# A change to a kernel

A Trainium2 kernel in raw Bass. Each change is traced through the code before it is run; then its result is given, and at the end why.

## The inputs

From the reference program:

~~~python
kernel_name = 'mk_adaln_attn_ffn_d1_seqx_r8_b8c92d'
~~~

The reference program's inputs, by name, type and shape:

~~~text
x: float32 [128, 32, 512]
cond_128: float32 [128, 128]
fside_S_0: float32 [32]
L0_cond_W0: float32 [128, 128]
L0_cond_b0: float32 [128]
L0_cond_W1: float32 [128, 128]
L0_cond_b1: float32 [128]
L0_cond_W2: float32 [128, 8]
L0_cond_b2: float32 [8]
L0_cond_weight: float32 [8, 32, 32, 1]
L0_cond_bias_k: float32 [8, 32]
L0_attn_in_proj_w: float32 [10304, 512]
L0_attn_conv_weight: float32 [6144, 4]
L0_attn_conv_bias: float32 [6144]
L0_attn_dt_bias: float32 [64]
L0_attn_A_log: float32 [64]
L0_attn_D: float32 [64]
L0_attn_norm_weight: float32 [4096]
L0_attn_out_proj_w: float32 [512, 4096]
L0_cond2_weight: float32 [32, 8, 9]
L0_cond2_c_weight: float32 [32, 128]
L0_ffn_qweight: int32 [8, 512, 16]
L0_ffn_lut4: float32 [512, 16]
L0_ffn_lut8: float32 [512, 256]
L0_ffn_bias: float32 [512]
~~~

## The kernel

This version passes the check below. Parts that the changes do not touch are left out, as marked.

~~~python
from contextlib import ExitStack
import concourse.bass as bass
from concourse import mybir
F32 = mybir.dt.float32
F32R = mybir.dt.float32r
I32 = mybir.dt.int32
U8 = mybir.dt.uint8
ALU = mybir.AluOpType
ACT = mybir.ActivationFunctionType
AX = mybir.AxisListType
ds = bass.ds
P = 128
NB, L, DM = 128, 32, 512
TOK = NB * L
BLK = 512
NBLK = TOK // BLK
TT = BLK // P
BT = P // L
KC = DM // P
H, HP, NS, G = 64, 64, 128, 8
INNER = H * HP
GN = G * NS
CONV = INNER + 2 * GN
HG = H // G
GI = INNER // G
CT = GI // P
TAPS = 4
EPS = 1e-5
NEXP = 8
NCODE = 256
OT = DM // P
NIT = G * NBLK
NW4, NW8 = 15, 17
NLOW = 16
# ... lines 35 to 43 left out
LOGA_CAP = 85.0
PASSES = ((0, 0), (0, 1), (1, 0))
NCV = 2 + CT
NPJ_ALL = NCV + CT
NWC = NCV + CT + KC
SEGB = TT * HG * L // 512
NSTAGE = 4
PREP = 8
NLD, NLD2 = 10, 4
TOP = 163808
LINE = 512
NEARLY = 9
RAW_AT = TOP - 4 * (TOK + 2 * TT * DM)
WT_BYTES = 4 * NPJ_ALL * 2 * DM
HT_BYTES = 4 * 2 * KC * BLK
# ... lines 59 to 63 left out
PROJ_BANK = (0, 1, 2, 0, 1, 2, 0, 1, 2, 0)
class Shared:
    pass
class Places:
    def __init__(self, nc, at, end):
        self.nc, self.at, self.end = nc, at, end
    def take(self, name, shape, dt=F32):
        self.at = (self.at + 31) // 32 * 32
        t = self.nc.alloc_sbuf_tensor_at(name, shape, dt, offset=self.at)
        size = {F32: 4, F32R: 4, I32: 4, U8: 1}[dt]
        for n in shape[1:]:
            size *= n
        self.at += size
        assert self.at <= self.end, name
        return t
    def skip_to_line_of(self, partner):
        self.at = (self.at + 31) // 32 * 32
        self.at += (partner - self.at) % LINE
        return self.at
# ... lines 83 to 88 left out
def weight_rows(a, n, g):
    if n >= NPJ_ALL:
        return a["L0_attn_out_proj_w"].rearrange("(m r) i -> r m i", r=R)[n - NPJ_ALL, :, ds(g * GI, GI)]
    first = ([2 * INNER + g * NS, 2 * INNER + GN + g * NS] + [INNER + g * GI + c * P for c in range(CT)]
             + [g * GI + c * P for c in range(CT)])
    return a["L0_attn_in_proj_w"][ds(first[n], P), :]
def mix_part(nc, a, sh, ctx):
    def sem(name):
        return ctx.enter_context(nc.semaphore(name))
    sb = Places(nc, sh.stage_at, sh.wot_at).take
    cond = sb("cond", [NB, 128])
    cond_t = sb("cond_t", [128, NB])
    cw = sb("cw", [L, 128])
    cw_t = sb("cw_t", [128, L])
    w0 = sb("w0", [128, 128])
    w1 = sb("w1", [128, 128])
    b0 = sb("b0", [128, 1])
    b1 = sb("b1", [128, 1])
    w2 = sb("w2", [128, NEXP])
    b2 = sb("b2", [NB, NEXP])
    bias_k = sb("bias_k", [NEXP, L])
    side = sb("side", [NB, L])
    h1 = sb("h1", [128, NB])
    h2 = sb("h2", [128, NB])
    logit = sb("logit", [NB, NEXP])
    nmax = sb("nmax", [NB, 1])
    esum = sb("esum", [NB, 1])
    erec = sb("erec", [NB, 1])
    att = sb("att", [NB, NEXP])
    att_t = sb("att_t", [NEXP, NB])
# ... lines 119 to 134 stand in the diff
    wdt_t = over_dtx.take("wdt_t", [P, 2, KC, H], F32R)
    ones_row = over_dtx.take("ones_row", [2, P], F32R)
    lut4 = over_dtx.take("lut4", [P, OT, NLOW])
    alog = over_dtx.take("alog", [P, H])
    dtb = over_dtx.take("dtb", [H, 1])
    byte_ones = over_dtx.take("byte_ones", [P, 4], U8)
    qw = Places(nc, sh.cbm_at, sh.cbm_at + 4 * TT * P).take("qw", [P, OT, 8, 16], I32)
    wdt = Places(nc, sh.segr_at + 12 * DM, sh.segr_at + 16 * DM).take("wdt", [H, DM])
    aggb_row = Places(nc, sh.acc_at, sh.acc_at + 16 * BLK).take("aggb_row", [2, 4 * BLK], F32R)
    p_mlp, p_wdt = sh.bank[4:6]
    p_h = sh.bank[2:4] + sh.bank[0:2]
# ... lines 146 to 155 stand in the diff
    s_act = sem("s1_act")
    s_dve = sem("s1_dve")
    s_rt = sem("s1_roundtrip")
    s_row = [sem(f"s1_bias_row{n}") for n in range(3)]
    s_rawin = [sem(f"s1_raw{n}") for n in range(NWC)]
# ... lines 161 to 166 stand in the diff
    s_lo = sem("s1_lo")
    s_hst = [sem(f"s1_hst{u}") for u in range(2)]
    s_dtp = sem("s1_dtp")
    s_dtabs = sem("s1_dtabs")
# ... lines 171 to 173 left out
    s_dt = sem("s1_dt")
    s_neg = sem("s1_neg")
    s_bits = sem("s1_bits")
    s_lutx = sem("s1_lutx")
    s_w4 = sem("s1_w4")
    s_plane = sem("s1_plane")
    sh.s_mixed = s_lo
    sh.s_turned = s_wps
# ... lines 182 to 190 stand in the diff
        k = n - NPJ_ALL
        return sh.wot[:, 0, :, k * P:(k + 1) * P], sh.bank[TURN[n]][:, :].rearrange("p (c d) -> p c d", c=CT)
    def low_of(n):
        if n < NPJ_ALL:
# ... lines 195 to 231 stand in the diff
                sp.wait_ge(s_hp, KC * (j + 1))
                load_x(block_at(j + 2), u)
            if j == 1:
                lo = block_at(4)
                sp.dma_start(aggb_row[:, 0:2 * BLK].bitcast(F32), rows[:, lo * BLK:(lo + 2) * BLK]).then_inc(s_row[1], 16)
            if j == 3:
                for place in (6, 7):
                    lo = block_at(place)
# ... lines 240 to 250 stand in the diff
            sp.wait_ge(s_hst[u], 16 * (NBLK // 2) + 16)
        sp.wait_ge(s_rt, 48)
    def gpsimd_part(pool):
        pool.memset(sh.ident[:, :], 0.0).then_inc(s_const, 1)
        pool.wait_ge(s_const, 1)
# ... lines 256 to 273 stand in the diff
            sel.append((0, [[L, BT], [1, L]], -1) if tri == "le" else (-1, [[-L, BT], [-1, L]], 1))
            for base, pat, cm in sel:
                pool.affine_select(out=v, in_=v, compare_op=ALU.is_ge, fill=0.0, base=base, pattern=pat,
                                   channel_multiplier=cm).then_inc(s_const, 1)
                n += 1
                pool.wait_ge(s_const, n)
        pool.memset(sh.neg_half[:, :], -0.5).then_inc(s_const, 1)
        pool.memset(sh.ones[:, :], 1.0).then_inc(s_const, 1)
        pool.memset(byte_ones[:, :], 1).then_inc(s_const, 1)
    def tensor_part(pe):
        def turn(n):
            pe.wait_ge(s_rawin[n], 16)
            if TURN_AFTER[n]:
                if TURN_AFTER[n] > NPJ_ALL:
                    pe.wait_ge(sh.s_wot, 16 * (TURN_AFTER[n] - NPJ_ALL))
                else:
                    pe.wait_ge(sh.s_wt[TURN_AFTER[n] - 1], 16)
# ... lines 291 to 338 stand in the diff
            if j > 1:
                pe.wait_ge(s_dtev, j - 1)
            for n, (l, r) in enumerate(PASSES):
                for k in range(KC):
                    ins = pe.matmul(p_dt[u][0:H, :], wdt_t[:, l, k, :], ht[u][:, r, k, :],
                                    start=(n == 0 and k == 0), stop=(n == 2 and k == KC - 1))
# ... lines 345 to 350 stand in the diff
                for t in range(TT):
# ... lines 352 to 371 stand in the diff
                    pe.wait_ge(s_row[2], 32)
                for k in (0, 1):
                    bias_row(j, k)
                for k in (0, 1):
# ... lines 376 to 379 left out
                for k in (2, 3):
                    mix_chunk(j, k)
                turn_dt(jj - 1)
            pe.wait_ge(s_x[1], 16 * jj + 16)
            for k in (0, 1):
# ... lines 385 to 414 stand in the diff
            act.wait_ge(s_wps, n + 1)
# ... lines 416 to 442 stand in the diff
        def softplus_log(jj):
            act.wait_ge(s_dtT, jj + 1)
            if jj:
                act.wait_ge(s_dt, jj)
            act.activation(sp_e[:, :], p_dtT[jj % 2][:, :], ACT.Abs).then_inc(s_dtabs, 1)
            act.wait_ge(s_dtabs, jj + 1)
            act.activation(sp_e[:, :], sp_e[:, :], ACT.Exp, scale=-1.0).then_inc(s_dtexp, 1)
            act.wait_ge(s_dtexp, 2 * jj + 1)
            act.activation(sp_e[:, :], sp_e[:, :], ACT.Ln, bias=1.0).then_inc(s_dtexp, 1)
        def high(j, k):
            if k == 0:
# ... lines 454 to 459 stand in the diff
            high(j, 1)
            if jj:
                evict_dt(j - 1)
            high(j, 2)
            high(j, 3)
# ... lines 465 to 488 stand in the diff
        WORDS = OT * DM // 4
        def take_bits():
            v = bit_words.rearrange("p (n t w s) -> p n t w s", n=8, t=OT, s=8)
            for s in range(8):
                ins = dve.tensor_scalar(v[:, :, :, :, s], qw[:, :, :, :].rearrange("p t n w -> p n t w"), s,
                                        byte_ones[:, :].bitcast(I32), ALU.logical_shift_right, ALU.bitwise_and)
            ins.then_inc(s_bits, 1)
        dve.sem_inc(s_lo, KC)
# ... lines 497 to 502 stand in the diff
        dve.tensor_reduce(nmax[:, :], logit[:, :], axis=AX.X, op=ALU.max, negate=True).then_inc(s_dve, 1)
        dve.wait_ge(s_act, 3)
        dve.reciprocal(erec[:, :], esum[:, :]).then_inc(s_dve, 1)
        dve.wait_ge(s_dve, 5)
        dve.tensor_scalar(att[:, :], att[:, :], erec[:, :], None, ALU.mult).then_inc(s_dve, 1)
# ... lines 508 to 514 stand in the diff
        dve.wait_ge(s_dve, 8)
        dve.tensor_tensor(aggb[:, 1, :], p_mlp[:, 208:208 + L], aggb[:, 0, :].bitcast(F32), ALU.subtract).then_inc(s_dve, 1)
        def weight_low(n):
            dve.wait_ge(s_whi, n + 1)
            (dst, ready), (hi, src) = low_of(n), high_of(n)
            dve.tensor_tensor(dst, src, hi.bitcast(F32), ALU.subtract).then_inc(ready, 16)
        for n in range(3):
            weight_low(n)
        dve.wait_ge(s_pe, 8)
        for u in range(2):
# ... lines 525 to 546 stand in the diff
        def join_high_bits():
            for b in (5, 6, 7):
                plane = bit_words[:, b * WORDS:(b + 1) * WORDS]
                ins = dve.tensor_scalar(plane, plane, b - 4, None, ALU.logical_shift_left)
            ins.then_inc(s_bits, 1)
            dve.wait_ge(s_bits, 4)
            for b in (4, 6):
                plane = bit_words[:, b * WORDS:(b + 1) * WORDS]
                ins = dve.tensor_tensor(plane, plane, bit_words[:, (b + 1) * WORDS:(b + 2) * WORDS], ALU.bitwise_or)
            ins.then_inc(s_bits, 1)
# ... lines 557 to 566 stand in the diff
            dve.wait_ge(s_dtexp, 2 * jj + 2)
            half = TT * H
            for u in range(2):
                slot = TT * block_at(2 * jj + u)
                ins = dve.scalar_tensor_tensor(sh.dt[:, slot:slot + TT, :].rearrange("p t h -> p (t h)"),
# ... lines 572 to 578 stand in the diff
                dve.tensor_scalar(dst.bitcast(I32), sh.mask0[:, jj, :], lut4[:, jj, 2 * n + 1:2 * n + 2].bitcast(I32),
                                  lut4[:, jj, 2 * n:2 * n + 1].bitcast(I32), ALU.bitwise_and, ALU.bitwise_xor).then_inc(s_w4, 1)
            def join(b, dst, src, done):
                if jj == 0:
# ... lines 583 to 628 stand in the diff
        dve.wait_ge(s_neg, 4)
        dve.wait_ge(s_dt, NBLK // 2)
    return sync_part, gpsimd_part, tensor_part, scalar_part, vector_part
def attend_part(nc, a, sh, ctx):
    def sem(name):
        return ctx.enter_context(nc.semaphore(name))
    place = Places(nc, next_place(nc), RAW_AT)
    sb = place.take
    sh.stage_at = place.at
    stage = [sb(f"stage{n}", [P, DM]) for n in range(NSTAGE)]
    wt, ht, acc = sh.wt, sh.ht, sh.acc
    sh.wot_at = place.at
    wot = sb("wot", [P, 2, CT, DM], F32R)
    sh.wnext_at = place.at
# ... lines 643 to 653 left out
    warm = sb("warm", [P, 1])
    gy_at = sh.gy_at = place.skip_to_line_of(sh.wot_at)
    gy = sb("gy", [P, CT, 2, BLK], F32R)
    sh.segr_at = place.skip_to_line_of(sh.mask_gtr_at)
    segr = sb("segr", [P, 2, TT * HG, L], F32R)
    decay = y[:, CT // 2:, :].rearrange("p c n -> p (c n)").rearrange("p (t h l) -> p t h l", t=TT, h=HG)
    sh.cbm_at = place.at
    cbm = sb("cbm", [P, TT, P])
    sh.cbm_flat = cbm[:, :, :].rearrange("p t n -> p (t n)")
    sh.dtx_at = place.at
# ... lines 664 to 666 left out
    sh.stage, sh.wot = stage, wot
    sh.acc_at = TOP + WT_BYTES + HT_BYTES
# ... lines 669 to 675 left out
    s_wt = [sem(f"s2_wt{n}") for n in range(NCV + CT)]
    s_wot = sem("s2_wot")
    sh.s_wt, sh.s_wot = s_wt, s_wot
# ... lines 679 to 694 left out
    s_exp = sem("s2_exp")
# ... lines 696 to 715 left out
    cw = a["L0_attn_conv_weight"]
# ... lines 717 to 719 left out
    def load_conv_params(g, queue):
        for lo, n, c0 in ((0, 1, INNER + g * NS), (1, 1, INNER + GN + g * NS), (2, CT, g * GI)):
            queue.dma_start(cvw[:, lo:lo + n, :], cw[ds(c0, n * P), :].rearrange("(c p) k -> p c k", p=P)).then_inc(s_cvp, 16)
            queue.dma_start(cvb[:, lo:lo + n], cb[ds(c0, n * P), :].rearrange("(c p) o -> p (c o)", p=P)).then_inc(s_cvp, 16)
    def first_params(sp):
        sp.sem_inc(s_accst, 16)
        sp.sem_inc(s_ht, 16)
        load_conv_params(0, sp)
        load_d_norm(0, sp)
    sh.first_params = first_params
# ... lines 730 to 733 left out
    def sync_part(sp):
# ... lines 735 to 743 left out
        def step(g, j, last, first=False):
# ... lines 745 to 747 left out
            turn = j == NBLK - 1 and not last
# ... lines 749 to 810 left out
    def gpsimd_part(pool):
# ... lines 812 to 821 left out
        for s in range(R):
            rows = slice(s * L, (s + 1) * L)
# ... lines 824 to 945 left out
    def scalar_part(act):
        def attend(g, j, prepare, first=False):
# ... lines 948 to 954 left out
            def high(c):
                act.wait_ge(s_u, CT * it + c + 1)
                act.activation(gy[:, c, 0, :], z[:, c, :], ACT.Copy).then_inc(s_uhi, 1)
                act.activation(y[:, c, :], y[:, c, :], ACT.Square).then_inc(s_sq, 1)
# ... lines 959 to 998 left out
    def vector_part(dve):
        lut8 = sh.lut8[:, :, :].rearrange("p t c -> p (t c)").bitcast(I32)
        la, lb, lc, ld = (x[:, :] for x in leaf)
        def attend(wt_tile, gl, j, prepare, first=False):
# ... lines 1003 to 1006 left out
            def pair(n, dst, done):
# ... lines 1008 to 1033 left out
            for n in range(NCV):
# ... lines 1035 to 1037 left out
                for k in range(1, TAPS):
                    src = bank[PROJ_BANK[n]][:, :].rearrange("p (b l) -> p b l", l=L)[:, :, 0:L - k]
                    dst = xc[:, n, :].rearrange("p (b l) -> p b l", l=L)[:, :, k:L]
# ... lines 1041 to 1148 left out
def mix_and_attend(nc, a, sh):
    with ExitStack() as ctx:
        sh.bank = sh.p_cv + [ctx.enter_context(nc.psum_tensor(f"bank{n}", [P, 512], F32)) for n in range(2, 8)]
# ... lines 1152 to 1155 left out
        with nc.Block() as block:
            @block.sync
            def _(sp):
# ... lines 1159 to 1161 left out
            def _(pool):
# ... lines 1163 to 1166 left out
            def _(pe):
# ... lines 1168 to 1171 left out
            def _(act):
# ... lines 1173 to 1176 left out
            def _(dve):
# ... lines 1178 to 1186 left out
def stage3(nc, a, sh, out):
    with ExitStack() as ctx:
        def sb(name, shape, dt=F32):
            return ctx.enter_context(nc.sbuf_tensor(name, shape, dt))
        def sem(name):
            return ctx.enter_context(nc.semaphore(name))
        w4, ctxb, bias, cbq = sh.w4_nat, sh.ctx_all, sh.bias, sh.cbq
# ... lines 1194 to 1197 left out
        xb = sb("x2b", [P, TT, DM])
# ... lines 1199 to 1235 left out
        with nc.Block() as block:
# ... lines 1237 to 1240 left out
            def _(sp):
# ... lines 1242 to 1273 left out
            def _(pool):
# ... lines 1275 to 1298 left out
            def _(pe):
# ... lines 1300 to 1342 left out
            def _(act):
# ... lines 1344 to 1347 left out
                def tile(j, t):
                    act.wait_ge(s_x3, TT * j + t + 3)
                    act.wait_ge(s_y, TT * j + t + 1)
                    act.activation(x3t[:, 0, t, :, :], x3[t % 2][:, :, :], ACT.Copy).then_inc(s_x3hi, 1)
# ... lines 1352 to 1363 left out
            def _(dve):
# ... lines 1365 to 1369 left out
                def weights_low(q):
                    for r in range(R):
                        dve.wait_ge(s_whi, R * q + r + 1)
                        dve.tensor_tensor(wq[:, q, 1, r, :], p_tr[R * q + r][:, :], wq[:, q, 0, r, :].bitcast(F32), ALU.subtract).then_inc(s_wlo, 1)
                dve.wait_ge(s_par, 32)
                def context(jj, u, t):
                    dve.wait_ge(s_cv, no(jj, u, t) + 1)
                    dve.wait_ge(s_x3lo, no(jj, u, t) + 1)
                    dve.tensor_tensor(x3[t % 2][:, :, :].rearrange("p r (b o) -> p r b o", o=L),
                                      p_cv[t % 2][:, :].rearrange("p (b r o) -> p r b o", r=R, o=L),
                                      ctxb[:, ds(no(jj, u, t) * P, P)].rearrange("p (b o) -> p b o", o=L).unsqueeze(1).to_broadcast([P, R, BT, L]),
                                      ALU.add).then_inc(s_x3, 1)
                def norm(jj, u, t):
                    dve.wait_ge(s_sq, no(jj, u, t) + 1)
                    dve.wait_ge(s_hot, 2 * no(jj, u, t) + 2)
                    dve.tensor_reduce(sqs[t % 2][:, :], sq[t % 2][:, :, :].rearrange("p r n -> p n r"), axis=AX.X, op=ALU.add).then_inc(s_sqs, 1)
# ... lines 1386 to 1390 left out
                def finish(jj, u, t):
# ... lines 1392 to 1396 left out
                    dve.scalar_tensor_tensor(res[u][:, t, :], p_y[t % 2][1][:, :], hot[:, t:t + 1], xb[:, t, :],
                                             ALU.mult, ALU.add).then_inc(s_half, 1)
                    dve.wait_ge(s_half, no(jj, u, t) + 1)
                    dve.scalar_tensor_tensor(res[u][:, t, :], p_y[t % 2][0][:, :], cold[:, t:t + 1], res[u][:, t, :],
                                             ALU.mult, ALU.add).then_inc(s_fin, 1)
# ... lines 1402 to 1419 left out
def build(nc, a, out):
    sh = Shared()
    with ExitStack() as ctx:
# ... lines 1423 to 1425 left out
        sh.ident = sb("ident", [P, P])
        sh.ones = sb("ones", [P, P])
        sh.w8 = sb("w8", [P, OT, DM])
        sh.cbn = sb("cbn", [P, CG, KW])
        sh.cbq = sb("cbq", [P, NQ, R, L])
        sh.gmask = sb("gmask", [P, P])
        def sem(name):
            return ctx.enter_context(nc.semaphore(name))
        sh.s_accst = sem("residual_stored")
        sh.s_cbn = sem("conv2_weights_loaded")
        sh.s_mask = sem("conv2_mask")
        sh.s_cbq = sem("conv2_weights_spread")
        sh.s_halo = sem("halo_zeroed")
        sh.s_w = sem("w4_loaded")
        sh.s_par = sem("ctx_bias_loaded")
        sh.s_x2 = [sem(f"rows_loaded{u}") for u in range(2)]
        sh.s_x2p = [[sem(f"phases_loaded{u}{h}") for h in range(2)] for u in range(2)]
        sh.s_cv = sem("conv2_done")
        sh.p_cv = [ctx.enter_context(nc.psum_tensor(f"p_cv{u}", [P, 512], F32)) for u in range(2)]
        def at_top(name, shape, offset, dt=F32):
            return nc.alloc_sbuf_tensor_at(name, shape, dt, offset=TOP + offset)
        sh.mix = nc.alloc_sbuf_tensor_at("mix", [P, NBLK * TT, P], F32, offset=RAW_AT)
        sh.xb = [nc.alloc_sbuf_tensor_at(f"xb{u}", [P, TT, DM], F32, offset=RAW_AT + 4 * TOK + 4 * TT * DM * u) for u in range(2)]
        sh.xc = nc.alloc_sbuf_tensor_at("xc", [P, NCV, BLK], F32, offset=RAW_AT)
# ... lines 1450 to 1456 stand in the diff
        sh.w4_nat = at_top("w4_nat", [P, OT, DM], W4_AT)
        sh.x2p0 = at_top("x2p0", [P, BLK // L, MW], X2P_AT)
        sh.x2_0 = at_top("x2_0", [P, TT, R, P], X2_AT)
        sh.ctx_all = at_top("ctx_all", [P, TOK], CTX_AT)
        sh.bias = at_top("bias", [P, DM], BIAS_AT)
# ... lines 1462 to 1464 left out
        sh.mask_cb = sb2("mask_cb", [P, P])
        sh.mask_gt = sb2("mask_gt", [P, P])
        sh.mask_gtr_at = next_place(nc)
        sh.mask_gtr = sb2("mask_gtr", [P, P], F32R)
        sh.mask_le = sb2("mask_le", [P, L])
        sh.neg_half = sb2("neg_half", [P, TT])
        sh.code_no = sb2("code_no", [P, NLOW])
        sh.dt = sb2("dt_all", [P, TOK // P, H])
        sh.neg_a = sb2("neg_a", [P, H])
        sh.mask0 = sb2("mask0", [P, OT, DM], I32)
        sh.low_bits = sb2("low_bits", [P, 4, OT, DM], U8)
        sh.hi = sb2("hi_code", [P, OT, DM], U8)
        sh.lut8 = sb2("lut8", [P, OT, NCODE])
        sh.h_d = nc.dram_tensor("h_d", (NBLK, P, 2 * KC * BLK), F32).ap()
        sh.acc_d = nc.dram_tensor("acc_d", (TOK, DM), F32).ap()
        sh.aggb_d = nc.dram_tensor("aggb_d", (2, NB, L), F32).ap()
        sh.ctxb_d = nc.dram_tensor("ctxb_d", (NB, L), F32).ap()
        sh.wt_d = nc.dram_tensor("wt_d", (G, NWC, P, 2 * KC * P), F32).ap()
        sh.w4_d = nc.dram_tensor("w4_d", (P, OT * DM), F32).ap()
# ... lines 1484 to 1504 left out
~~~

## The check

Each version is built for the chip and then run in the instruction-level simulator with its race detector on. The run must end, and the outputs must be finite and agree with the reference within bounds. A version can fail by a data race, a semaphore race, a deadlock, NaN or inf, wrong values, a read of memory that it has not written, or a refusal by the build. The simulator fills memory that was never written with NaN and refuses most reads of bytes that still belong to an earlier tile.

## Change 1, to the kernel above

~~~diff
--- before.py
+++ after.py
@@ -119,16 +119,15 @@
     att_p = sb("att_p", [NEXP, NB])
     aggb = sb("aggb", [NB, 2, L], F32R)
     ctxb = sb("ctxb", [NB, L])
-    mix, xb, bits = sh.mix, sh.xb, sh.bits
+    mix, xb = sh.mix, sh.xb
+    bits = Places(nc, sh.wot_at, sh.wnext_at).take("bits", [P, 8, OT, DM], U8)
     w4 = Places(nc, sh.wnext_at, sh.wnext_at + 4 * OT * DM).take("w4", [P, OT, DM])
     ht = [Places(nc, sh.gy_at, sh.gy_at + HT_BYTES).take("ht_out", [P, 2, KC, BLK], F32R), sh.ht]
-    raw = Places(nc, sh.gy_at, sh.gy_at + HT_BYTES).take("raw", [P, NEARLY - 1, DM])
-    raw_last = Places(nc, sh.wnext_at, sh.wnext_at + 4 * DM).take("raw_last", [P, DM])
     over_segr = Places(nc, sh.segr_at, sh.segr_at + 4 * 2 * TT * HG * L)
     leaf = [over_segr.take(f"leaf4_{n}", [P, DM]) for n in range(3)]
     sp_e = over_segr.take("sp_e", [P, 2 * TT * H])
-    over_segr = Places(nc, sh.segr_at, sh.segr_at + 4 * 2 * TT * HG * L)
-    turned = over_segr.take("turned", [P, 2, L // 2, L])
+    raw = [nc.alloc_sbuf_tensor_at(f"raw{n}", [P, DM], F32, offset=TOP + 4 * DM * (2 * n + 1)) for n in range(NPJ_ALL)]
+    turned = Places(nc, sh.wnext_at + 8 * DM, sh.wnext_at + 16 * DM).take("turned", [P, 2, L // 2, L])
     experts = Places(nc, sh.dtx_at, sh.dtx_at + 4 * L * L).take("experts", [NEXP, L * L])
     over_dtx = Places(nc, sh.dtx_at, sh.dtx_at + 4 * TT * GI)
     dt_v = over_dtx.take("dt_v", [H, 2, BLK])
@@ -146,10 +145,15 @@
     p_agg = sh.bank[0:2]
     p_dt = sh.bank[6:8]
     p_dtT = [p_mlp, p_wdt]
-    TURN = (3, 6, 7, 3, 6, 7, 6, 7, 6, 6, 3, 4, 5, 6)
-    TURN_AFTER = (0, 0, 0, 1, 2, 3, 5, 6, 7, 9, 0, 0, 0, 10)
-    s_ld = sem("s1_loaded")
-    s_ld2 = sem("s1_loaded_later")
+    TURN = (3, 6, 7, 4, 6, 7, 4, 5, 4, 5, 4, 6, 2, 3)
+    TURN_AFTER = (0, 0, 0, 0, 2, 3, 4, 0, 7, 8, 0, 0, 0, 0)
+    s_cond = sem("s1_cond_loaded")
+    s_net = [sem(f"s1_net{n}_loaded") for n in range(3)]
+    s_exp = sem("s1_experts_loaded")
+    s_side = sem("s1_side_loaded")
+    s_wdt = sem("s1_wdt_loaded")
+    s_dtp_in = sem("s1_dt_params_loaded")
+    s_zero = sem("s1_mix_zeroed")
     s_q = sem("s1_q_loaded")
     s_const = sem("s1_const")
     s_pe = sem("s1_pe")
@@ -161,6 +165,8 @@
     s_wps = sem("s1_weights_turned")
     s_whi = sem("s1_weights_high")
     s_mix = sem("s1_mix")
+    s_mix2 = sem("s1_mix_second_part")
+    s_mix3 = sem("s1_mix_third_part")
     s_x = [sem(f"s1_x{u}") for u in range(2)]
     s_hp = sem("s1_hp")
     s_hi = sem("s1_hi")
@@ -182,9 +188,9 @@
     def block_at(place):
         return (place + 1) % NBLK
     def raw_chunk(n):
-        if n < NEARLY - 1:
-            return raw[:, n, :]
-        return ([raw_last] + sh.stage + [sh.cbm_flat])[n - NEARLY + 1][:, :]
+        if n < NPJ_ALL:
+            return raw[n][:, :]
+        return sh.stage[n - NPJ_ALL][:, :]
     def high_of(n):
         if n < NPJ_ALL:
             return sh.wt[:, n, 0, :, :].rearrange("p k c -> p (k c)"), sh.bank[TURN[n]][:, :]
@@ -195,37 +201,42 @@
             return sh.wt[:, n, 1, :, :].rearrange("p k c -> p (k c)"), sh.s_wt[n]
         k = n - NPJ_ALL
         return sh.wot[:, 1, :, k * P:(k + 1) * P], sh.s_wot
-    def copy_block(copy, c):
+    def copy_block(copy, c, lo, hi):
         rows = slice(c * L, (c + 1) * L)
-        copy(mix[rows, :, c * L:(c + 1) * L], turned[rows, :, :, :].rearrange("p u o t -> p t (u o)")).then_inc(s_mix, 1)
+        return copy(mix[rows, lo:hi, c * L:(c + 1) * L], turned[rows, :, :, lo:hi].rearrange("p u o t -> p t (u o)"))
+    def act_copy(act):
+        return lambda dst, src: act.activation(dst, src, ACT.Copy)
     def by_position(plane):
         return plane.rearrange("p t (w s k) -> p t w k s", s=8, k=4)
     def sync_part(sp):
-        for dst, src in ((cond[:, :], a["cond_128"]), (w0[:, :], a["L0_cond_W0"]),
-                         (b0[:, :], a["L0_cond_b0"].rearrange("(p o) -> p o", o=1)),
-                         (w1[:, :], a["L0_cond_W1"]),
-                         (b1[:, :], a["L0_cond_b1"].rearrange("(p o) -> p o", o=1)),
-                         (w2[:, :], a["L0_cond_W2"])):
-            sp.dma_start(dst, src).then_inc(s_ld, 16)
+        sp.dma_start(cond[:, :], a["cond_128"]).then_inc(s_cond, 16)
+        sp.dma_start(w0[:, :], a["L0_cond_W0"]).then_inc(s_net[0], 16)
+        sp.dma_start(b0[:, :], a["L0_cond_b0"].rearrange("(p o) -> p o", o=1)).then_inc(s_net[0], 16)
+        sp.dma_start(w1[:, :], a["L0_cond_W1"]).then_inc(s_net[1], 16)
+        sp.dma_start(b1[:, :], a["L0_cond_b1"].rearrange("(p o) -> p o", o=1)).then_inc(s_net[1], 16)
+        sp.dma_start(w2[:, :], a["L0_cond_W2"]).then_inc(s_net[2], 16)
         x_blk = a["x"].rearrange("b i d -> (b i) d").rearrange("(j t p) d -> j p t d", t=TT, p=P)
         def load_x(j, u):
             sp.dma_start(xb[u][:, :, :], x_blk[ds(j, 1)].rearrange("o p t d -> p (o t) d")).then_inc(s_x[u], 16)
-        for n in range(NEARLY):
+        for n in range(NPJ_ALL - 1):
             sp.dma_start(raw_chunk(n), weight_rows(a, n, 0)).then_inc(s_rawin[n], 16)
         for u in range(2):
             sp.sem_inc(s_hst[u], 16)
             load_x(block_at(u), u)
-        sp.wait_ge(s_dve, 10)
-        sp.dma_start(sh.aggb_d.rearrange("h b o -> b h o"), aggb[:, :, :].bitcast(F32)).then_inc(s_rt, 16)
-        sp.dma_start(sh.ctxb_d, ctxb[:, :]).then_inc(s_rt, 16)
-        sp.wait_ge(s_rt, 32)
+        sp.dma_start(raw_chunk(NPJ_ALL - 1), weight_rows(a, NPJ_ALL - 1, 0)).then_inc(s_rawin[NPJ_ALL - 1], 16)
+        sh.first_params(sp)
         rows = sh.aggb_d.rearrange("h b o -> h (b o)")
-        sp.dma_start(aggb_row[:, :].bitcast(F32), rows[:, block_at(0) * BLK:(block_at(3) + 1) * BLK]).then_inc(s_row[0], 16)
         w_v = a["L0_cond2_weight"].rearrange("(q o) i k -> q i o k", o=CG)
         for s in range(R):
             for q in range(L // CG):
                 lo = s * L + q * CG
                 sp.dma_start(sh.cbn[lo:lo + CG, :, :], w_v[q]).then_inc(sh.s_cbn, 16)
+        sp.wait_ge(s_pe, 8)
+        sp.wait_ge(s_dve, 10)
+        sp.wait_ge(s_rt, 32)
+        sp.wait_ge(s_row[0], 32)
+        for n in range(NPJ_ALL, NWC):
+            sp.dma_start(raw_chunk(n), weight_rows(a, n, 0)).then_inc(s_rawin[n], 16)
         for j in range(NBLK):
             u = j % 2
             if j < NBLK - 2:
@@ -240,11 +251,6 @@
                     sp.dma_start(aggb_row[:, (place - 4) * BLK:(place - 3) * BLK].bitcast(F32), rows[:, lo * BLK:(lo + 1) * BLK]).then_inc(s_row[2], 16)
             sp.wait_ge(s_lo, KC * (j + 1) + KC)
             sp.dma_start(sh.h_d[block_at(j)], ht[u][:, :, :, :].rearrange("p a k n -> p (a k n)").bitcast(F32)).then_inc(s_hst[u], 16)
-            if j == 2:
-                sh.first_params(sp)
-            if j == 4:
-                for n in range(NEARLY, NWC):
-                    sp.dma_start(raw_chunk(n), weight_rows(a, n, 0)).then_inc(s_rawin[n], 16)
         sp.wait_ge(s_w4, NW4 * OT)
         sp.dma_start(sh.w4_d, w4[:, :, :].rearrange("p t i -> p (t i)")).then_inc(s_rt, 16)
         for u in range(2):
@@ -256,18 +262,23 @@
         pool.affine_select(out=sh.ident[:, :], in_=sh.ident[:, :], compare_op=ALU.not_equal, fill=1.0,
                            base=0, pattern=[[-1, P]], channel_multiplier=1).then_inc(s_const, 1)
         pool.memset(ones_row[:, :].bitcast(F32), 1.0).then_inc(s_const, 1)
-        pool.memset(mix[:, :, :], 0.0).then_inc(s_const, 1)
         q_v = a["L0_ffn_qweight"].rearrange("n (t p) w -> t p n w", p=P)
         for t in range(OT):
             pool.dma_start(qw[:, t, :, :], q_v[t]).then_inc(s_q, 16)
         pool.dma_start(lut4[:, :, :], a["L0_ffn_lut4"].rearrange("(t p) c -> p t c", p=P)).then_inc(s_q, 16)
         pool.dma_start(sh.lut8[:, :, :], a["L0_ffn_lut8"].rearrange("(t p) c -> p t c", p=P)).then_inc(s_q, 16)
+        for dst, src in ((side[:, :], a["fside_S_0"].partition_broadcast(NB)),):
+            pool.dma_start(dst, src).then_inc(s_side, 16)
+        pool.dma_start(wdt[:, :], a["L0_attn_in_proj_w"][INNER + CONV:INNER + CONV + H, :]).then_inc(s_wdt, 16)
+        pool.dma_start(dtb[:, :], a["L0_attn_dt_bias"].rearrange("(p o) -> p o", o=1)).then_inc(s_dtp_in, 16)
+        pool.dma_start(alog[:, :], a["L0_attn_A_log"].partition_broadcast(P)).then_inc(s_dtp_in, 16)
+        pool.memset(mix[:, :, :], 0.0).then_inc(s_zero, 1)
         pool.iota(sh.code_no[:, :], pattern=[[1, NLOW]], base=0, channel_multiplier=0,
                   allow_small_or_imprecise_dtypes=True).then_inc(s_const, 1)
         pool.memset(sh.mask_cb[:, :], 1.0).then_inc(s_const, 1)
         pool.memset(sh.mask_gt[:, :], 1.0).then_inc(s_const, 1)
-        pool.wait_ge(s_const, 7)
-        n = 7
+        pool.wait_ge(s_const, 6)
+        n = 6
         for m, tri in ((sh.mask_cb, "le"), (sh.mask_gt, "gt")):
             v = m[:, :].rearrange("p (c l) -> p c l", l=L)
             sel = [(0, [[-L, BT], [0, L]], 1), (L - 1, [[L, BT], [0, L]], -1)]
@@ -291,48 +302,56 @@
             for k in range(KC):
                 ins = pe.transpose(sh.bank[TURN[n]][:, k * P:(k + 1) * P], raw_chunk(n)[:, k * P:(k + 1) * P], sh.ident[:, :])
             ins.then_inc(s_wps, 1)
-        pe.wait_ge(s_ld, 16 * NLD)
+        def warm(times, where=p_wdt):
+            for _ in range(times):
+                pe.transpose(where[:, 0:P], sh.ident[:, :], sh.ident[:, :])
         pe.wait_ge(s_const, 2)
+        warm(6)
+        pe.wait_ge(s_cond, 32)
         pe.transpose(p_mlp[:, 0:NB], cond[:, :], sh.ident[:, :])
         pe.transpose(p_mlp[:, NB:NB + L], cw[:, :], sh.ident[0:L, 0:L]).then_inc(s_pe, 1)
+        warm(1)
         pe.wait_ge(s_dve, 2)
+        pe.wait_ge(s_net[0], 32)
         pe.matmul(p_mlp[:, 256:256 + NB], w0[:, :], cond_t[:, :], start=True, stop=True).then_inc(s_pe, 1)
         pe.matmul(p_h[0][:, 0:L], cond_t[:, :], cw_t[:, :], start=True, stop=True).then_inc(s_pe, 1)
         turn(0)
         pe.wait_ge(s_act, 1)
+        pe.wait_ge(s_net[1], 32)
         pe.matmul(p_mlp[:, 384:384 + NB], w1[:, :], h1[:, :], start=True, stop=True).then_inc(s_pe, 1)
         turn(1)
         pe.wait_ge(s_act, 2)
+        pe.wait_ge(s_net[2], 32)
         pe.matmul(p_mlp[:, 192:192 + NEXP], h2[:, :], w2[:, :], start=True, stop=True).then_inc(s_pe, 1)
         turn(2)
+        warm(1)
         pe.wait_ge(s_dve, 6)
         pe.transpose(p_agg[0][0:NEXP, 0:NB], att[:, :], sh.ident[:, :]).then_inc(s_pe, 1)
+        warm(1)
         pe.wait_ge(s_dve, 7)
+        pe.wait_ge(s_exp, 32)
         pe.matmul(p_mlp[:, 208:208 + L], att_t[:, :], bias_k[:, :], start=True, stop=True).then_inc(s_pe, 1)
         for u in range(2):
             ins = pe.matmul(p_agg[u][:, :], att_p[:, :], experts[:, u * 512:(u + 1) * 512],
                             start=True, stop=True)
         ins.then_inc(s_pe, 1)
-        pe.wait_ge(s_ld2, 16 * NLD2)
+        pe.wait_ge(s_dve, 10)
+        turn(3)
+        pe.wait_ge(s_wdt, 16)
         for k in range(KC):
             ins = pe.transpose(p_wdt[:, k * H:(k + 1) * H], wdt[:, k * P:(k + 1) * P], sh.ident[0:H, 0:H])
         ins.then_inc(s_pe, 1)
-        for n in range(3, NEARLY):
-            turn(n)
-        pe.wait_ge(s_mix, BT)
-        def bias_row(j, k, last=False):
-            if not last:
-                pe.wait_ge(s_lo, KC * j + k + 1)
-            ins = pe.matmul(p_h[k][:, :], ones_row[:, :], aggb_row[:, j % 4 * BLK:(j % 4 + 1) * BLK],
-                            start=not last, stop=last, skip_group_check=True)
-            if last:
-                ins.then_inc(s_hp, 1)
-        def mix_chunk(j, k, alone=False):
+        turn(4)
+        warm(2, p_h[0])
+        def bias_row(j, k):
+            pe.wait_ge(s_lo, KC * j + k + 1)
+            pe.matmul(p_h[k][:, :], ones_row[:, :], aggb_row[:, j % 4 * BLK:(j % 4 + 1) * BLK],
+                      start=True, stop=False, skip_group_check=True)
+        def mix_chunk(j, k):
             for t in range(TT):
                 ins = pe.matmul(p_h[k][:, t * P:(t + 1) * P], xb[j % 2][:, t, k * P:(k + 1) * P], mix[:, TT * block_at(j) + t, :],
-                                start=(alone and t == 0), stop=(not alone and t == TT - 1), skip_group_check=True)
-            if not alone:
-                ins.then_inc(s_hp, 1)
+                                start=False, stop=(t == TT - 1), skip_group_check=True)
+            ins.then_inc(s_hp, 1)
         def dt_block(j):
             u = j % 2
             pe.wait_ge(s_lo, KC * (j + 1) + KC)
@@ -345,6 +364,8 @@
             ins.then_inc(s_dtp, 1)
         def turn_dt(jj):
             pe.wait_ge(s_dtev, 2 * jj + 2)
+            if jj < 2:
+                pe.wait_ge(sh.s_wt[8 + jj], 16)
             if jj > 1:
                 pe.wait_ge(s_dt, jj - 1)
             for u in range(2):
@@ -352,20 +373,25 @@
                     ins = pe.transpose(p_dtT[jj % 2][:, (TT * u + t) * H:(TT * u + t + 1) * H], dt_v[:, u, t * P:(t + 1) * P],
                                        sh.ident[0:H, 0:H])
             ins.then_inc(s_dtT, 1)
+        pe.wait_ge(s_row[0], 32)
+        pe.wait_ge(sh.s_wt[0], 16)
+        pe.wait_ge(s_dve, 11)
+        for k in range(KC):
+            bias_row(0, k)
         pe.wait_ge(s_x[0], 16)
+        pe.wait_ge(s_mix, BT)
         for k in range(KC):
-            if k == 1:
-                pe.wait_ge(sh.s_wt[3], 16)
-            mix_chunk(0, k, alone=True)
-        pe.wait_ge(s_row[0], 16)
-        for k in range(KC):
-            bias_row(0, k, last=True)
-        pe.wait_ge(s_dve, 12)
-        pe.wait_ge(sh.s_wt[NEARLY - 1], 16)
+            mix_chunk(0, k)
+        turn(5)
+        turn(6)
         for jj in range(NBLK // 2):
             j = 2 * jj
             if jj:
                 pe.wait_ge(s_x[0], 16 * jj + 16)
+                if jj == 1:
+                    pe.wait_ge(s_mix2, BT)
+                elif jj == 2:
+                    pe.wait_ge(s_mix3, 2 * BT)
                 if jj == 2:
                     pe.wait_ge(s_row[1], 16)
                 elif jj == 3:
@@ -385,30 +411,35 @@
                 bias_row(j + 1, k)
             for k in (0, 1):
                 mix_chunk(j + 1, k)
+            if jj == 0:
+                pe.wait_ge(s_dve, 12)
+                pe.wait_ge(sh.s_wt[4], 16)
             dt_block(j)
+            if jj == 0:
+                turn(7)
+                turn(8)
             for k in (2, 3):
                 bias_row(j + 1, k)
             for k in (2, 3):
                 mix_chunk(j + 1, k)
+            if jj == 0:
+                turn(9)
+                pe.wait_ge(sh.s_wt[5], 16)
+        pe.wait_ge(s_dt, NBLK // 2 - 1)
+        turn(10)
         pe.wait_ge(s_dtev, NBLK - 1)
-        pe.wait_ge(s_dt, NBLK // 2 - 1)
-        for n in range(NEARLY, NEARLY + 4):
-            turn(n)
+        turn(11)
         dt_block(NBLK - 1)
-        for n in range(NEARLY + 4, NWC):
-            turn(n)
+        turn(12)
+        turn(13)
         pe.wait_ge(sh.s_wot, 48)
         turn_dt(NBLK // 2 - 1)
     def scalar_part(act):
-        for dst, src in ((cw[:, :], a["L0_cond2_c_weight"]), (b2[:, :], a["L0_cond_b2"].partition_broadcast(NB)),
-                         (experts[:, :], a["L0_cond_weight"].rearrange("k o i u -> k (o i u)")),
-                         (bias_k[:, :], a["L0_cond_bias_k"])):
-            act.dma_start(dst, src).then_inc(s_ld, 16)
-        for dst, src in ((side[:, :], a["fside_S_0"].partition_broadcast(NB)),
-                         (wdt[:, :], a["L0_attn_in_proj_w"][INNER + CONV:INNER + CONV + H, :]),
-                         (dtb[:, :], a["L0_attn_dt_bias"].rearrange("(p o) -> p o", o=1)),
-                         (alog[:, :], a["L0_attn_A_log"].partition_broadcast(P))):
-            act.dma_start(dst, src).then_inc(s_ld2, 16)
+        act.dma_start(cw[:, :], a["L0_cond2_c_weight"]).then_inc(s_cond, 16)
+        act.dma_start(b2[:, :], a["L0_cond_b2"].partition_broadcast(NB)).then_inc(s_net[2], 16)
+        act.dma_start(bias_k[:, :], a["L0_cond_bias_k"]).then_inc(s_exp, 16)
+        act.dma_start(experts[:, :], a["L0_cond_weight"].rearrange("k o i u -> k (o i u)")).then_inc(s_exp, 16)
+        act.wait_ge(s_net[0], 32)
         act.wait_ge(s_pe, 2)
         act.activation(h1[:, :], p_mlp[:, 256:256 + NB], ACT.Gelu, bias=b0[:, :]).then_inc(s_act, 1)
         def weight_high(n):
@@ -416,27 +447,31 @@
             dst, src = high_of(n)
             act.activation(dst, src, ACT.Copy).then_inc(s_whi, 1)
         weight_high(0)
+        act.wait_ge(s_net[1], 32)
         act.wait_ge(s_pe, 4)
         act.activation(h2[:, :], p_mlp[:, 384:384 + NB], ACT.Gelu, bias=b1[:, :]).then_inc(s_act, 1)
         act.wait_ge(s_dve, 4)
         act.activation(att[:, :], logit[:, :], ACT.Exp, bias=nmax[:, :], accum_out=esum[:, :]).then_inc(s_act, 1)
         weight_high(1)
         weight_high(2)
+        act.wait_ge(s_dve, 10)
+        for h in range(2):
+            act.dma_start(aggb_row[h:h + 1, :].bitcast(F32), aggb[block_at(0) * (BLK // L):(block_at(3) + 1) * (BLK // L), h, :].bitcast(F32)).then_inc(s_row[0], 16)
+        act.dma_start(sh.aggb_d.rearrange("h b o -> b h o"), aggb[:, :, :].bitcast(F32)).then_inc(s_rt, 16)
+        act.dma_start(sh.ctxb_d, ctxb[:, :]).then_inc(s_rt, 16)
         act.wait_ge(s_dve, 11)
-        act.wait_ge(s_const, 4)
+        act.wait_ge(s_zero, 1)
         for c in (0, 1):
-            copy_block(lambda dst, src: act.activation(dst, src, ACT.Copy), c)
-        for n in range(3, NEARLY):
-            weight_high(n)
+            copy_block(act_copy(act), c, TT * block_at(0), TT * block_at(2)).then_inc(s_mix, 1)
+        weight_high(3)
         act.wait_ge(s_pe, 9)
         act.activation(wdt_t[:, 0, :, :].rearrange("p k h -> p (k h)"), p_wdt[:, 0:KC * H], ACT.Copy).then_inc(s_act, 1)
-        act.wait_ge(s_const, 15)
-        act.activation(sh.mask_gtr[:, :], sh.mask_gt[:, :], ACT.Copy).then_inc(s_neg, 1)
-        act.wait_ge(s_neg, 2)
-        act.activation(sh.neg_a[:, :], alog[:, :], ACT.Exp).then_inc(s_neg, 1)
+        weight_high(4)
         def evict_dt(j):
             u = j % 2
             act.wait_ge(s_dtp, j + 1)
+            if j == 0:
+                act.wait_ge(s_dtp_in, 32)
             if j > 1:
                 act.wait_ge(s_dtT, j // 2)
             act.activation(dt_v[:, u, :], p_dt[u][0:H, :], ACT.Identity, bias=dtb[:, :]).then_inc(s_dtev, 1)
@@ -454,6 +489,9 @@
                 act.wait_ge(s_hst[j % 2], 16 * (j // 2) + 16)
             act.wait_ge(s_hp, KC * j + k + 1)
             act.activation(ht[j % 2][:, 0, k, :], p_h[k][:, :], ACT.Copy).then_inc(s_hi, 1)
+        def low_plane(b):
+            act.activation(sh.low_bits[:, b, :, :].rearrange("p t (w k s) -> p t w k s", s=8, k=4), by_position(bits[:, b, :, :]),
+                           ACT.Copy).then_inc(s_plane, 1)
         for jj in range(NBLK // 2):
             j = 2 * jj
             high(j, 0)
@@ -465,24 +503,41 @@
             if jj:
                 softplus_log(jj - 1)
             else:
+                weight_high(5)
+                weight_high(6)
+                for c in range(BT):
+                    copy_block(act_copy(act), c, TT * block_at(2), TT * block_at(4)).then_inc(s_mix2, 1)
+            high(j + 1, 0)
+            high(j + 1, 1)
+            evict_dt(j)
+            if jj == 0:
+                weight_high(7)
+                weight_high(8)
+            high(j + 1, 2)
+            high(j + 1, 3)
+            if jj == 0:
+                weight_high(9)
                 act.wait_ge(s_bits, 1)
                 for b in (1, 2, 3):
-                    act.activation(sh.low_bits[:, b, :, :].rearrange("p t (w k s) -> p t w k s", s=8, k=4), by_position(bits[:, b, :, :]),
-                                   ACT.Copy).then_inc(s_plane, 1)
+                    low_plane(b)
+            elif jj == 1:
+                for c in range(BT):
+                    copy_block(act_copy(act), c, TT * block_at(4), NBLK * TT).then_inc(s_mix3, 1)
+                    copy_block(act_copy(act), c, 0, TT).then_inc(s_mix3, 1)
+                act.wait_ge(s_const, 14)
+                act.activation(sh.mask_gtr[:, :], sh.mask_gt[:, :], ACT.Copy).then_inc(s_neg, 1)
+                act.wait_ge(s_neg, 2)
+                act.activation(sh.neg_a[:, :], alog[:, :], ACT.Exp).then_inc(s_neg, 1)
+            elif jj == 2:
                 act.wait_ge(s_bits, 6)
                 act.activation(sh.hi[:, :, :].rearrange("p t (w k s) -> p t w k s", s=8, k=4), by_position(bits[:, 4, :, :]),
                                ACT.Copy).then_inc(s_plane, 1)
                 act.wait_ge(s_plane, 4)
-            high(j + 1, 0)
-            high(j + 1, 1)
-            evict_dt(j)
-            high(j + 1, 2)
-            high(j + 1, 3)
-        for n in range(NEARLY, NEARLY + 4):
-            weight_high(n)
+        weight_high(10)
+        weight_high(11)
         evict_dt(NBLK - 1)
-        for n in range(NEARLY + 4, NWC):
-            weight_high(n)
+        weight_high(12)
+        weight_high(13)
         softplus_log(NBLK // 2 - 1)
     def vector_part(dve):
         bit_words = bits[:, :, :, :].rearrange("p n t i -> p (n t i)").bitcast(I32)
@@ -497,6 +552,7 @@
         dve.wait_ge(s_pe, 1)
         dve.tensor_copy(cond_t[:, :], p_mlp[:, 0:NB]).then_inc(s_dve, 1)
         dve.tensor_copy(cw_t[:, :], p_mlp[:, NB:NB + L]).then_inc(s_dve, 1)
+        dve.wait_ge(s_net[2], 32)
         dve.wait_ge(s_pe, 5)
         dve.tensor_tensor(logit[:, :], p_mlp[:, 192:192 + NEXP], b2[:, :], ALU.add).then_inc(s_dve, 1)
         dve.wait_ge(s_dve, 3)
@@ -508,7 +564,7 @@
         dve.wait_ge(s_pe, 6)
         dve.tensor_copy(att_t[:, :], p_agg[0][0:NEXP, 0:NB])
         dve.tensor_copy(att_p[:, :].rearrange("k (c t) -> k c t", c=BT), p_agg[0][0:NEXP, 0:NB].rearrange("k (t c) -> k c t", c=BT)).then_inc(s_dve, 1)
-        dve.wait_ge(s_ld2, 16 * NLD2)
+        dve.wait_ge(s_side, 16)
         dve.wait_ge(s_pe, 7)
         dve.tensor_copy(aggb[:, 0, :], p_mlp[:, 208:208 + L]).then_inc(s_dve, 1)
         dve.tensor_tensor(ctxb[:, :], p_h[0][:, 0:L], side[:, :], ALU.add).then_inc(s_dve, 1)
@@ -525,22 +581,24 @@
             ins = dve.transpose(turned[:, u, :, :].rearrange("p o t -> p (o t)"), p_agg[u][:, :])
         ins.then_inc(s_dve, 1)
         dve.wait_ge(s_dve, 11)
-        dve.wait_ge(s_const, 4)
+        dve.wait_ge(s_zero, 1)
         for c in (2, 3):
-            copy_block(dve.tensor_copy, c)
-        for n in range(3, NEARLY):
-            weight_low(n)
+            copy_block(dve.tensor_copy, c, TT * block_at(0), TT * block_at(2)).then_inc(s_mix, 1)
+        weight_low(3)
         dve.wait_ge(s_act, 4)
         dve.tensor_tensor(wdt_t[:, 1, :, :].rearrange("p k h -> p (k h)"), p_wdt[:, 0:KC * H],
                           wdt_t[:, 0, :, :].rearrange("p k h -> p (k h)").bitcast(F32), ALU.subtract).then_inc(s_dve, 1)
-        dve.wait_ge(s_neg, 1)
-        dve.tensor_scalar(alog[:, :], alog[:, :], LOGA_CAP, None, ALU.min).then_inc(s_neg, 1)
+        weight_low(4)
         dve.wait_ge(s_q, 16 * (OT + 2))
-        for lut in (lut4, sh.lut8):
-            pair = lut[:, :, :].rearrange("p t (c u) -> p t c u", u=2).bitcast(I32)
-            dve.tensor_tensor(pair[:, :, :, 1], pair[:, :, :, 1], pair[:, :, :, 0], ALU.bitwise_xor).then_inc(s_lutx, 1)
-        dve.wait_ge(s_const, 16)
+        dve.wait_ge(s_const, 15)
         take_bits()
+        def low_part(j, k):
+            dve.wait_ge(s_hi, KC * j + k + 1)
+            dve.tensor_tensor(ht[j % 2][:, 1, k, :], p_h[k][:, :], ht[j % 2][:, 0, k, :].bitcast(F32), ALU.subtract).then_inc(s_lo, 1)
+        for k in range(KC):
+            low_part(0, k)
+        weight_low(5)
+        weight_low(6)
         dve.wait_ge(s_bits, 1)
         dve.tensor_scalar(sh.mask0[:, :, :].rearrange("p t (w k s) -> p t w k s", s=8, k=4), by_position(bits[:, 0, :, :]), -1.0, None,
                           ALU.mult).then_inc(s_bits, 1)
@@ -557,10 +615,19 @@
             dve.wait_ge(s_bits, 5)
             plane = bit_words[:, 4 * WORDS:5 * WORDS]
             dve.tensor_tensor(plane, plane, bit_words[:, 6 * WORDS:7 * WORDS], ALU.bitwise_or).then_inc(s_bits, 1)
+        low_part(1, 0)
+        low_part(1, 1)
+        weight_low(7)
+        weight_low(8)
         dve.tensor_reduce(sh.mask_le[:, :], sh.mask_cb[:, :].rearrange("p (c l) -> p l c", l=L), axis=AX.X,
                           op=ALU.add).then_inc(s_bits, 1)
-        dve.wait_ge(s_neg, 3)
-        dve.tensor_scalar(sh.neg_a[:, :], sh.neg_a[:, :], -1.0, None, ALU.mult).then_inc(s_neg, 1)
+        join_high_bits()
+        for lut in (lut4, sh.lut8):
+            pair = lut[:, :, :].rearrange("p t (c u) -> p t c u", u=2).bitcast(I32)
+            dve.tensor_tensor(pair[:, :, :, 1], pair[:, :, :, 1], pair[:, :, :, 0], ALU.bitwise_xor).then_inc(s_lutx, 1)
+        low_part(1, 2)
+        low_part(1, 3)
+        weight_low(9)
         dve.wait_ge(s_bits, 3)
         dve.wait_ge(s_lutx, 2)
         def softplus(jj):
@@ -572,7 +639,7 @@
                                                p_dtT[jj % 2][:, u * half:(u + 1) * half], 0.0,
                                                sp_e[:, u * half:(u + 1) * half], ALU.max, ALU.add)
             ins.then_inc(s_dt, 1)
-        def low_pair(jj):
+        def decode(jj):
             def pair(n, dst, done=0):
                 if NW4 * jj + done:
                     dve.wait_ge(s_w4, NW4 * jj + done)
@@ -583,46 +650,43 @@
                     dve.wait_ge(s_plane, b)
                 dve.wait_ge(s_w4, NW4 * jj + done)
                 dve.copy_predicated(dst, sh.low_bits[:, b, jj, :], src).then_inc(s_w4, 1)
-            def low_part(u, k):
-                dve.wait_ge(s_hi, KC * (2 * jj + u) + k + 1)
-                dve.tensor_tensor(ht[u][:, 1, k, :], p_h[k][:, :], ht[u][:, 0, k, :].bitcast(F32), ALU.subtract).then_inc(s_lo, 1)
+            def next_low(n):
+                place = 2 * KC + 6 * jj + n
+                low_part(place // KC, place % KC)
+                if place in (3 * KC + 2, 5 * KC + 2, 7 * KC + 2):
+                    softplus(place // KC // 2 - 1)
             la, (lb, lc, ld) = w4[:, jj, :], [x[:, :] for x in leaf]
-            low_part(0, 0)
-            if jj == 0:
-                for k in range(1, KC):
-                    low_part(0, k)
-                join_high_bits()
-                dve.wait_ge(s_mix, BT)
             pair(0, la)
             pair(1, lb)
-            if jj:
-                low_part(0, 1)
             pair(2, lc)
+            next_low(0)
             join(1, la, lb, 2)
-            if jj:
-                low_part(0, 2)
             pair(3, ld)
+            next_low(1)
             pair(4, lb, 4)
-            if jj:
-                low_part(0, 3)
             join(1, lc, ld, 5)
             pair(5, ld, 7)
+            next_low(2)
             join(2, la, lc, 7)
-            low_part(1, 0)
             pair(6, lc, 9)
             join(1, lb, ld, 8)
-            low_part(1, 1)
+            next_low(3)
             pair(7, ld, 11)
-            low_part(1, 2)
+            next_low(4)
             join(1, lc, ld, 12)
-            if jj:
-                softplus(jj - 1)
-            low_part(1, 3)
+            if jj == 1:
+                dve.wait_ge(s_dtp_in, 32)
+                dve.wait_ge(s_neg, 1)
+                dve.tensor_scalar(alog[:, :], alog[:, :], LOGA_CAP, None, ALU.min).then_inc(s_neg, 1)
+            elif jj == 2:
+                dve.wait_ge(s_neg, 3)
+                dve.tensor_scalar(sh.neg_a[:, :], sh.neg_a[:, :], -1.0, None, ALU.mult).then_inc(s_neg, 1)
             join(2, lb, lc, 13)
+            next_low(5)
             join(3, la, lb, 14)
-        for jj in range(NBLK // 2):
-            low_pair(jj)
-        for n in range(NEARLY, NWC):
+        for jj in range(OT):
+            decode(jj)
+        for n in range(NPJ_ALL, NWC):
             weight_low(n)
         softplus(NBLK // 2 - 1)
         dve.wait_ge(s_hst[0], 16 * (NBLK // 2) + 16)
@@ -1450,7 +1514,6 @@
         sh.z = nc.alloc_sbuf_tensor_at("z", [P, CT, BLK], F32, offset=RAW_AT + 4 * NCV * BLK)
         sh.y = nc.alloc_sbuf_tensor_at("y", [P, CT, BLK], F32, offset=RAW_AT + 4 * (NCV + CT) * BLK)
         sh.leaf8 = [nc.alloc_sbuf_tensor_at(f"leaf8_{n}", [P, DM], F32, offset=RAW_AT + 4 * (NCV + 2 * CT) * BLK + 4 * DM * n) for n in range(2)]
-        sh.bits = at_top("bits", [P, 8, OT, DM], WT_BYTES, U8)
         sh.wt = at_top("wt", [P, NCV + CT, 2, KC, P], 0, F32R)
         sh.ht = at_top("ht", [P, 2, KC, BLK], WT_BYTES, F32R)
         sh.acc = at_top("acc", [P, TT, DM], WT_BYTES + HT_BYTES)
~~~

### Trace

1. Hunks in order.
 - 119: `bits` moves to the `wot` bytes, `raw` to ten slices of `wt`, `turned` to `wnext_at + 4096`.
 - 146/161: new `TURN`, `TURN_AFTER`; `s_ld`/`s_ld2` split; `s_zero`, `s_mix2`, `s_mix3` added.
 - 182/195: `raw_chunk`, `copy_block` with `lo, hi`; SP loads reordered, `first_params` moved early, last four raw chunks gated.
 - 256: pool loads `side`, `wdt`, `dtb`, `alog`; `mix` zeroing counted on `s_zero`; `s_const` total drops by one.
 - 291 to 385 (PE): `warm`, turns interleaved, `bias_row` before `mix_chunk`, new PSUM waits.
 - 385 to 465 (ACT): load waits, `aggb_row` DMAs, copies in three parts, `s_neg` work moved to the tail of `jj == 1`.
 - 497 to 628 (DVE): `low_part` hoisted, `decode`/`next_low`, `s_neg` work moved into `decode`.
 - 1450: `sh.bits` removed.

2. Does `raw` collide with `wt`? `wt` spends 2*4*128*4 = 4096 bytes per n, and `raw[n]` sits at 4096n + 2048, the low half of the same n. `weight_low(n)` writes it after `s_whi >= n+1`, ACT after `s_wps >= n+1`, which the turn of n raises after reading. Closed.

3. `bits` is 8*4*512 = 16384 bytes, equal to `wot` (2*4*512*4). `wot[:,0]` covers planes 0 to 3, `wot[:,1]` planes 4 to 7. ACT reaches `weight_high(10)` after `act.wait_ge(s_bits, 6)` and `act.wait_ge(s_plane, 4)`; DVE writes the low half after `s_whi`. These accesses are ordered.

4. `turned` covers `w4` tiles 2 and 3. The third copies raise `s_mix3` to 8, PE waits for `2 * BT` = 8 before block 4, then `s_hp`, `s_hi` and `low_part(4, 3)` precede `decode(2)`. Overwriting is ordered. The slot ranges are 4:12, 12:20, 20:32 and 0:4, so all 32 slots are copied.

5. PSUM. Turn 3 takes bank 4 after `s_dve` 10, past every `p_mlp` read. Turns 4, 5, 6, 8, 9 wait for weights 1, 2, 3, 6, 7, whose banks are 6, 7, 4, 4, 5: matched. Turn 7 (bank 5) follows `s_dve` 12. `turn_dt(0)` and `turn_dt(1)` wait for weights 8 and 9, banks 4 and 5. Turn 10 (bank 4) follows `s_dt` 3; turn 11 (bank 6) follows `s_dtev` 7; turns 12 and 13 (banks 2, 3) follow `dt_block(7)`, which waits `s_lo` 36. `warm` writes bank 5 before the `wdt` transposes and bank 2 after `s_dve` 10. All close.

6. `bias_row(0, k)` reads `ones_row`, whose memset is the third `s_const` increment. What orders it? PE waits only for `s_const` 2. The old order went through `s_mix` and `s_const` 4; `s_mix` is now waited for after the bias rows. Also waited: `s_row[0]`, `s_wt[0]`, `s_dve` 11, none of which follows a wait on a pool compute increment past 2. The remaining path is pool DMA completion (`s_wdt`, `s_side`), issued after the memset. For GPSIMD the Trainium skill's "GPSIMD Engine Reference" says completion gates only what waits on the instruction's semaphore. This is a possible race; whether the detector takes the DMA path as an order is not settled by the lines.

7. `aggb_row` takes `aggb` partitions 16 to 79, 64*32 = 2048 values per h, the same order as columns 512 to 2559 of the flattened rows. `s_row[0]` is 32 and waited at 32. SP refills slots 0 and 1 after `s_hp` 8. Closed on values; the shapes are [1, 2048] and [64, 32], with equal counts.

8. Stage bytes: SP gates chunks 10 to 13 on `s_pe` 8, `s_dve` 10, `s_rt` 32, `s_row[0]` 32, past every reader of `aggb`, `ctxb`, `att_p`. Closed. `s_const`: one increment removed, so the waits 7, 15, 16 becoming 6, 14, 15 are consistent.

9. DVE against ACT, first trips. ACT at `jj = 0` gives `s_hi` 1 to 8. DVE does lows of blocks 0 and 1 before `decode`, and `weight_high(5)` to `(9)` alternate with matching lows. `decode(0)` takes places 8 + 0..5 = 8 to 13, blocks 2 and 3 (first two chunks), needing `s_hi` up to 14, which ACT supplies at `jj = 1`. PE needs `s_mix2` 4, raised at `jj = 0`. No block here.

10. Trip `jj = 1` of ACT: `high(2, 0..3)` and `high(3, 0..3)` bring `s_hi` to 16. The tail then does the eight copies to `s_mix3`, waits `s_const` 14, raises `s_neg` to 1 with `mask_gtr`, and meets `act.wait_ge(s_neg, 2)`. Who gives the second increment?

11. The only supplier is DVE's `dve.tensor_scalar(alog[:, :], alog[:, :], LOGA_CAP, ...)`, now in `decode` under `if jj == 1:`, after `join(1, lc, ld, 12)`. Before it in program order stand `next_low(0)` to `next_low(4)`. With jj = 1, `place = 2 * KC + 6 * jj + n` is 14, 15, 16, 17, 18.
 - n = 0: `low_part(3, 2)` waits `s_hi` 15, then `softplus(0)`, whose `s_dtexp` 2 came from ACT's `softplus_log(0)` at `jj = 1`. Passes.
 - n = 1: `low_part(3, 3)` waits 16. Passes.
 - n = 2: `low_part(4, 0)` waits `s_hi` >= 4*4 + 0 + 1 = 17.

12. Increment 17 of `s_hi` is `high(4, 0)`, at ACT's `jj = 2`, behind the `s_neg` 2 wait. Could something pre-increment? `dve.sem_inc(s_lo, KC)` touches only `s_lo`; `high` alone raises `s_hi`. Could another place raise `s_neg`? The increments are ACT 1, DVE 2, ACT 3, DVE 4, agreeing with the final `dve.wait_ge(s_neg, 4)`. The wait stands directly on the ACT stream inside the loop, so nothing steps over it. DVE holds at `s_hi` 17, ACT at `s_neg` 2: a cycle of two.

13. Others follow: PE can do block 4's first chunks, then lacks `s_lo`; SP waits for `s_lo`. In the old code the capping of `alog` preceded the low parts, so the cycle is new. The second pair (`s_neg` 3, in `decode(2)`) would have been harmless.

14. Weighing: the cycle of steps 10 to 12 is met on every schedule. The unordered `ones_row` read of step 6 comes earlier but depends on how the pool DMA order is counted. The forecast is that the run stops with ACT and DVE waiting on each other.

Verdict before the run: it deadlocks (chance of passing: 3 in 100).

### Result

The version failed with a data race.

~~~text
RaceCondition: Single-core race (core 0)
READ(ones_row_130) without proper synchronization with prior op WRITE(ones_row_130) which is Pool instruction #8, but this READ is only synchronized with Pool instructions through #7.
Prior Instruction I-928 :  PL Memset out=[dt.float32@ones_row_130_set:[[128, 2], [1, 128]]] mode=Const constant=1065353216  update:S[s1_const]++1
Current Instruction I-1105 :  PE Matmult wait:S[s1_lo]>=1 out=[dt.float32@bank2_set:[[512, 128], [1, 512]]] in=[dt.float32r@aggb_row_137_set:[[2048, 2], [1, 512]], dt.float32r@ones_row_130_set:[[128, 2], [1, 128]]] start_tensor_calc=True stop_tensor_calc=False tile_size=(32, 128) tile_position=(0, 0) 
~~~

## Trying a fix

Step 6 found it: the PE matmul in `bias_row(0, k)` reads `ones_row_130`, written by Pool instruction #8, while PE is synchronized only through #7. A wait for `s_const` 3 supplies the order. The hidden cycle of steps 10 to 12 needs ACT's `s_neg` 2 wait one trip later.

~~~diff
--- before.py
+++ after.py
@@ -377,4 +377,5 @@
         pe.wait_ge(sh.s_wt[0], 16)
         pe.wait_ge(s_dve, 11)
+        pe.wait_ge(s_const, 3)
         for k in range(KC):
             bias_row(0, k)
@@ -527,7 +528,7 @@
                 act.wait_ge(s_const, 14)
                 act.activation(sh.mask_gtr[:, :], sh.mask_gt[:, :], ACT.Copy).then_inc(s_neg, 1)
+            elif jj == 2:
                 act.wait_ge(s_neg, 2)
                 act.activation(sh.neg_a[:, :], alog[:, :], ACT.Exp).then_inc(s_neg, 1)
-            elif jj == 2:
                 act.wait_ge(s_bits, 6)
                 act.activation(sh.hi[:, :, :].rearrange("p t (w k s) -> p t w k s", s=8, k=4), by_position(bits[:, 4, :, :]),
~~~

Count 3 of `s_const` is the `ones_row` memset. ACT now raises `s_hi` to 24 before it waits for `s_neg` 2, and DVE needs only 19 to cap `alog`. `decode(2)` then waits for `s_neg` 3, which ACT gives before `high(6, 0)`, so no new cycle appears. The risk left is an early load in `first_params`, whose tiles lie in left-out lines, or another unordered access hidden so far. Chance of passing: 80 in 100.

The patched version passed the check.

The pass confirms the two hunks together. No hunk was run alone, and the patched version was not run on a chip. The patch cures the race and, by the recount, the cycle. It gives up only the place of the `neg_a` exponential, now at the end of ACT's trip `jj == 2`. By the code, capping `alog` ahead of `next_low(2)` in `decode(1)` would also break the cycle.

## Why change 1 failed

The deciding rule, from the message and the Trainium skill's "GPSIMD Engine Reference" together: the read is ordered by a wait that covers the memset's completion, directly or through a chain of waits and increments, and no such wait stands ahead of it. Before the change, `pe.wait_ge(s_mix, BT)` stood ahead of the bias rows, and the copies counted there waited for `s_const` 4. The copies now wait for `s_zero`, and the bias rows no longer follow them.

The second fault's rule: a wait must not stand ahead, in its own engine's stream, of the increment that its supplier first needs.

On a chip the outcome of the race alone is unclear: the memset is very likely finished long before the `wdt` load completes, but no page makes that DMA's completion a guarantee for the memset.

The trace in hindsight. The deciding wrong step is 14. Step 13 also errs about PE, though the cycle does not turn on it. By then `low_part(3, 3)` has brought `s_lo` to 20, enough for all four chunks of block 4. PE then stops in `turn_dt(1)`, which waits for `s_dtev` 4, because ACT has evicted only blocks 0 to 2. Step 6 found the exact pair and rightly saw that nothing waits past `s_const` 2, then left open whether "pool DMA completion (`s_wdt`, `s_side`)" counts as an order. The page cited there says that completion gates what waits on that instruction's semaphore; neither DMA semaphore is the memset's. Step 14 then ranked the cycle above a read that PE meets much earlier, at block 0, and treated the missing wait as merely possible.

The cycle of steps 10 to 12 recounts correctly. It is a second fault that was never run, since the race stopped the version first. The patched version lacks it: ACT meets its wait for `s_neg` 2 after `s_hi` 24, while DVE caps `alog` once it has 19.

To carry over. When PE work is moved ahead of a wait, list every operand that wait had protected, and require another wait, direct or through other engines, that covers the completion of each operand's writer. For a Pool memset that Pool has neither waited for nor drained before it issues the DMA, a later Pool DMA's semaphore is no substitute.
